# A change to a kernel

A Trainium2 kernel in raw Bass. Each change is traced through the code before it is run; then its result is given, and at the end why.

## The inputs

From the reference program:

~~~python
kernel_name = 'mk_gps_d2_gnn_r8_df8da5'
~~~

The reference program's inputs, by name, type and shape:

~~~text
x: float32 [1250, 512]
src: int32 [20000]
dst: int32 [20000]
L0_gnn_Wl0: float32 [512, 512]
L0_gnn_bl0: float32 [512]
L0_gnn_Wr0: float32 [512, 512]
L0_gnn_Wl1: float32 [512, 512]
L0_gnn_bl1: float32 [512]
L0_gnn_Wr1: float32 [512, 512]
L0_mix_w_qkv: float32 [1536, 512]
L0_mix_w_proj: float32 [512, 512]
L0_mix_b_proj: float32 [512]
L0_mix_w_q: float32 [8, 64]
L0_mix_w_k: float32 [8, 64]
L0_ffn_Wr: float32 [512, 8]
L0_ffn_br: float32 [8]
L0_ffn_W1: float32 [8, 512, 256]
L0_ffn_b1: float32 [8, 256]
L0_ffn_W2: float32 [8, 256, 512]
L0_ffn_b2: float32 [8, 512]
L1_gnn_t_emb: float32 [256]
L1_gnn_W: float32 [512, 512]
L1_gnn_b: float32 [512]
L1_gnn_Wt: float32 [256, 512]
L1_gnn_bt: float32 [512]
L1_mix_Wq: float32 [512, 512]
L1_mix_bq: float32 [512]
L1_mix_Wk: float32 [512, 512]
L1_mix_bk: float32 [512]
L1_mix_Wv: float32 [512, 512]
L1_mix_bv: float32 [512]
L1_mix_Wo: float32 [512, 512]
L1_mix_bo: float32 [512]
L1_mix_gamma: float32 [512]
L1_mix_beta: float32 [512]
L1_ffn_gate_w: float32 [64, 512]
L1_ffn_gate_b: float32 [64]
L1_ffn_w1: float32 [64, 512, 256]
L1_ffn_w3: float32 [64, 512, 256]
L1_ffn_w2: float32 [64, 256, 512]
~~~

## The kernel

This version passes the check below. Parts that the changes do not touch are left out, as marked.

~~~python
from contextlib import ExitStack
import concourse.bass as bass
from concourse import mybir
F32 = mybir.dt.float32
F16 = mybir.dt.float16
BF16 = mybir.dt.bfloat16
I32 = mybir.dt.int32
U32 = mybir.dt.uint32
ALU = mybir.AluOpType
ACT = mybir.ActivationFunctionType
AX = mybir.AxisListType
N, D, EDGES = 1250, 512, 20000
NP = 125
NT = N // NP
KD = D // 128
# ... lines 16 to 18 left out
CH = [(0, 500), (500, 500), (1000, 250)]
NC = len(CH)
# ... lines 21 to 30 left out
WSETS = 4
# ... lines 32 to 38 left out
class Products:
    def __init__(self):
        self.at, self.order, self.count = {}, [], {"act": 0, "dve": 0}
    def add(self, key, consumer):
        self.count[consumer] += 1
        self.at[key] = (len(self.order), consumer, self.count[consumer])
        self.order.append(key)
    def bank(self, key):
        return self.at[key][0] % BANKS
    def done(self, key):
        return self.at[key][0] + 1
    def used(self, key):
        return self.at[key][1:]
# ... lines 52 to 54 left out
class Moe:
    def __init__(self, name, sem, experts, blocks, gated, wring, hot, routes, rank, iota128, iota_s, rows, sums,
                 r0b, idxf, gates, expert_of, cum_i, nload, nblk, cuma, cumb, junk, bcols, shifted, idxg, idxs, idxt,
                 route_now, chosen, earlier, b1=None, b2=None):
        self.experts, self.blocks, self.gated = experts, blocks, gated
        self.width = 2 * H1N if gated else H0
        self.parts = 6 if gated else 3
        self.wring, self.hot, self.routes, self.rank = wring, hot, routes, rank
# ... lines 63 to 91 left out
def plan_products():
    pr = Products()
    def turn(ln):
        for t in range(NT):
            pr.add(("turn", ln, t), "act")
    for c in range(NC):
        pr.add(("count", c), "dve")
    pr.add(("countcol",), "dve")
    turn(0)
    for name, consumer in (("agg0", "dve"), ("h1", "act")):
        for k in range(KD):
            for c in range(NC):
                pr.add((name, k, c), consumer)
                for a, part in BETWEEN.get((name, k, c), []):
                    if part == "logit":
                        for piece in range(NC):
# ... lines 108 to 114 left out
    for k in range(KD):
        for c in range(NC):
            pr.add(("agg1", k, c), "dve")
    for k in range(KD):
        pr.add(("wmix", k), "dve")
    for t in range(NT):
        pr.add(("sage", t), "dve")
        pr.add(("mix", t), "dve")
    turn(1)
    pr.add(("route0",), "dve")
# ... lines 125 to 134 stand in the diff
    for p in range(KD):
        pr.add(("kv", p), "dve")
    for p in range(KD):
        for c in range(NC):
            pr.add(("norm", p, c), "dve")
            pr.add(("attn", p, c), "dve")
            pr.add(("agg2", p, c), "act")
# ... lines 142 to 145 left out
    turn(3)
# ... lines 147 to 153 left out
def gps_kernel(nc, x, src, dst, ident_d, same_d, head_d, before_d, iota_d, win_d, cols_d, wl0t, wr0t, wl1t, bl1, wr1t,
               wq, wqt, wk, wkt, wv, wprojt, bproj, wr, br, w1e, b1e, w2e, b2e, zeros_d,
               wg, bg, wt, bt, wq1, wk1, bk1, wv1, bv1, wo1, bo1, gamma, beta,
               gwt, gb, w1, w3, w2, xf0_d, y0_d, xf_d, out):
    pr = plan_products()
    with ExitStack() as ctx:
        def sb(name, shape, dt=F32):
            return ctx.enter_context(nc.sbuf_tensor(name, shape, dt))
        def sem(name):
            return ctx.enter_context(nc.semaphore(name))
        X = sb("X", [128, NT, D])
        XN = sb("XN", [128, NT, D])
        XNT = sb("XNT", [128, KD, N])
        AT = sb("AT", [128, NT * N])
# ... lines 168 to 170 left out
        WW = sb("W", [128, 4 * KD * D])
        W = [WW[:, i * KD * D:(i + 1) * KD * D] for i in range(4)]
        SM = sb("SM", [128, 3 * D])
        ident = sb("ident", [128, 128])
        head8 = sb("head8", [128, KD, HEADS])
        cols = sb("cols", [128, 40])
        st = sb("st", [NP, NT, 6])
        mv = sb("mv", [NP, NT, 2])
        nv = sb("nv", [NP, 4, NT])
# ... lines 180 to 189 left out
        xraw = T2[0:NP, :].rearrange("p (t d) -> p t d", t=NT)
# ... lines 191 to 195 left out
        w4 = [w.rearrange("p (k d) -> p k d", k=KD) for w in W]
# ... lines 197 to 237 left out
        colv = cols[:, 0:20].rearrange("p (a k) -> p a k", k=KD)
        lane = cols[:, 36:40]
        C_BL0, C_WQ, C_WK, C_BQ, C_TE = 0, 1, 2, 3, 4
        product_done = sem("product_done")
        act_used = sem("act_used")
        dve_used = sem("dve_used")
        used_sem = {"act": act_used, "dve": dve_used}
# ... lines 245 to 258 left out
        var_ready, std_ready, xn_ready = sem("var_ready"), sem("std_ready"), sem("xn_ready")
        L = {}
# ... lines 261 to 265 left out
        def brow(v, n=NP):
            return v.rearrange("(a d) -> a d", a=1).to_broadcast([n, v.shape[0]])
        def wview(v):
            return v.rearrange("(k p) o -> p k o", p=128)
        names = ["wl0", "wr0", "wl1", "wr1", "wqt", "wq", "cols", "wk", "wkt", "wv", "wproj", "bl1b", "bprojb",
                 "router", "br", "b1", "b2", "iota0", "before0", "wt", "bgb", "btb", "wg",
                 "wq1", "wk1", "wv1", "bk", "bv", "wo", "bo", "gamma", "beta", "same", "gw", "gb", "before", "outs"]
# ... lines 273 to 275 left out
        m0_done = sem("m0_done")
        rows_out, rows0_out = sem("rows_out"), sem("rows0_out")
        x_ready = sem("x_ready")
        z_ready, xb_ready, xg_ready = sem("z_ready"), sem("xb_ready"), sem("xg_ready")
        gcnb_ready = sem("gcnb_ready")
        exp_ready, map_ready = sem("exp_ready"), sem("map_ready")
# ... lines 282 to 287 stand in the diff
        r0 = [H1[0:NP, i * 80:(i + 1) * 80].rearrange("p (t e) -> p t e", t=NT) for i in range(6)]
        brb = H1[0:NP, 480:488]
        iota8 = sb("iota8", [NP, 8])
        def pair_of(at, width):
            return [T1[:, at + i * width:at + (i + 1) * width] for i in range(2)]
        xg, xt_, ysb = pair_of(0, D), pair_of(1024, D), pair_of(2048, D)
# ... lines 294 to 297 left out
        ones_row = ones[0:1, 0:1].to_broadcast([1, 128])
        B_H, B_X, B_TH, B_IDX, B_Y = [0, 1], [2, 3], 4, 5, [6, 7]
        def tables(at, experts, blocks):
            t, o = at
            take_ = []
            for width in (blocks, blocks, blocks, blocks, experts, experts, experts, experts, experts, experts, 12):
# ... lines 304 to 309 left out
        def routes_of(v, experts):
            return v.bitcast(BF16).rearrange("p (e t c) -> p e t c", e=experts, t=NT)
# ... lines 312 to 319 left out
        m0 = Moe("m0", sem, E0, BLOCKS0, False, wring=WW[:, :].rearrange("p (s f) -> p s f", s=WSETS),
                 hot=hot_of(H1, 512), routes=routes_of(H1[0:NP, 3900:4020], E0), rank=H1[0:NP, 4200:4280],
# ... lines 322 to 328 left out
        gcnb, bkb, bvb = SM[0:NP, 0:512], SM[0:NP, 512:1024], SM[0:NP, 1024:1536]
        btmp = T2[0:NP, 1536:2048]
        kr, vr, qc = xraw, h1r, t1c
        z16, aggc = x16, H1[:, 0:KD * N].rearrange("p (k n) -> p k n", k=KD)
        otc = XNT
# ... lines 334 to 340 left out
        m1 = Moe("m1", sem, E1, BLOCKS1, True, wring=AT[:, 0:WSETS * 3072].rearrange("p (s f) -> p s f", s=WSETS),
# ... lines 342 to 356 left out
        def _(sp):
# ... lines 358 to 365 left out
            for t in range(NT):
                sp.dma_start(xraw[:, t, :], x[t * NP:(t + 1) * NP, :]).then_inc(x_in[t], 16)
            sp.dma_start(x4[0], wview(wl0t)).then_inc(L["wl0"], 16)
            sp.dma_start(x4[1], wview(wr0t)).then_inc(L["wr0"], 16)
            sp.dma_start(cols[:, :], cols_d).then_inc(L["cols"], 16)
            sp.dma_start(w4[2], wview(wqt)).then_inc(L["wqt"], 16)
            sp.dma_start(w4[3], wview(wq)).then_inc(L["wq"], 16)
            sp.dma_start(w4[0], wview(wk)).then_inc(L["wk"], 16)
            sp.dma_start(w4[1], wview(wkt)).then_inc(L["wkt"], 16)
            sp.dma_start(routerw, wview(wr)).then_inc(L["router"], 16)
            sp.wait_ge(product_done, pr.done(("lw", 0)))
            sp.dma_start(w4[3], wview(wv)).then_inc(L["wv"], 16)
            sp.wait_ge(product_done, pr.done(("glob", 1)))
            sp.dma_start(w4[0], wview(wl1t)).then_inc(L["wl1"], 16)
            sp.dma_start(w4[1], wview(wr1t)).then_inc(L["wr1"], 16)
            sp.wait_ge(product_done, pr.done(("h1", KD - 1, NC - 1)))
            sp.dma_start(x4[0], wview(wprojt)).then_inc(L["wproj"], 16)
            sp.wait_ge(product_done, pr.done(("agg1", KD - 1, NC - 1)))
# ... lines 384 to 388 left out
            sp.wait_ge(product_done, pr.done(("mix", NT - 1)))
            sp.wait_ge(dve_used, pr.used(("mix", NT - 1))[1])
# ... lines 391 to 393 left out
            sp.dma_start(m0.b1, b1row).then_inc(L["b1"], 16)
            sp.dma_start(m0.b2, b2row.to_broadcast([128, E0 * D])).then_inc(L["b2"], 16)
            sp.dma_start(m0.iota_s, iota_d[0:NP, 0:SB]).then_inc(L["iota0"], 16)
# ... lines 397 to 409 left out
            def experts_loop(m):
                loads = 48 if m.gated else 32
                for s_ in range(WSETS):
                    expert(m, slice(s_, s_ + 1), s_)
                    if s_:
                        sp.wait_ge(m.ew_in[s_ - 1], loads)
                        sp.sem_inc(m.weights_arrived, 1)
                sp.wait_ge(m.table_ready, 1)
                with sp.Fori(1, m.experts // WSETS) as g:
                    for s_ in range(WSETS):
# ... lines 420 to 427 left out
                        sp.sem_inc(m.weights_arrived, 1)
                sp.wait_ge(m.ew_in[WSETS - 1], loads * m.experts // WSETS)
                sp.sem_inc(m.weights_arrived, 1)
            for t in range(NT):
                sp.wait_ge(xn_ready, NT + t + 1)
                sp.dma_start(xf0_d[t * NP:(t + 1) * NP, :], XN[0:NP, t, :]).then_inc(rows0_out, 16)
            experts_loop(m0)
            sp.wait_ge(m0_done, 1)
            for t in range(NT):
                sp.dma_start(XN[0:NP, t, :], y0_d[t * NP:(t + 1) * NP, :]).then_inc(x_in[t], 16)
            sp.dma_start(wt2, wview(wt)).then_inc(L["wt"], 16)
            sp.dma_start(gcnb, brow(bg)).then_inc(L["bgb"], 16)
            sp.dma_start(btmp, brow(bt)).then_inc(L["btb"], 16)
            for i, (n_, v) in enumerate((("wq1", wq1), ("wk1", wk1), ("wv1", wv1))):
                sp.dma_start(w4[1 + i], wview(v)).then_inc(L[n_], 16)
            sp.dma_start(bkb, brow(bk1)).then_inc(L["bk"], 16)
            sp.dma_start(bvb, brow(bv1)).then_inc(L["bv"], 16)
            sp.wait_ge(product_done, pr.done(("q", KD - 1, NC - 1)))
            sp.dma_start(w4[1], wview(wo1)).then_inc(L["wo"], 16)
            sp.wait_ge(product_done, pr.done(("v", NT - 1)))
            sp.dma_start(w4[2], wview(wg)).then_inc(L["wg"], 16)
            sp.dma_start(same, same_d).then_inc(L["same"], 16)
            sp.dma_start(bob, brow(bo1)).then_inc(L["bo"], 16)
            sp.wait_ge(dve_used, pr.used(("v", NT - 1))[1])
            sp.dma_start(gammab, brow(gamma)).then_inc(L["gamma"], 16)
            sp.dma_start(betab, brow(beta)).then_inc(L["beta"], 16)
            sp.wait_ge(product_done, pr.done(("gcn", NT - 1)))
# ... lines 455 to 457 left out
            sp.dma_start(m1.iota_s, iota_d[0:NP, 0:SB]).then_inc(L["before"], 16)
# ... lines 459 to 461 left out
            for t in range(NT):
                sp.wait_ge(xn_ready, 3 * NT + t + 1)
                sp.dma_start(xf_d[t * NP:(t + 1) * NP, :], XN[0:NP, t, :]).then_inc(rows_out, 16)
            experts_loop(m1)
            sp.wait_ge(rows_out, 16 * 2 * NT)
        @block.gpsimd
        def _(pool):
            pool.wait_ge(lims_cand, 1)
            nc.gpsimd.partition_all_reduce(red, cand, ER, bass.bass_isa.ReduceOp.max).then_inc(lims_red, 1)
            for m in (m0, m1):
                for rows in (m.rows, m.sums):
                    pool.dma_start(rows[N:N + SB, :], zeros_d).then_inc(m.scattered, 16)
            for t in range(NT):
# ... lines 475 to 478 left out
                nc.gpsimd.tensor_scalar(b, XN[0:NP, t, :], XSCALE, None, ALU.mult).then_inc(pstep, 1)
                pool.wait_ge(pstep, t + 1)
                nc.gpsimd.tensor_tensor(x16[1][:, t, :], b, x16[0][:, t, :], ALU.subtract).then_inc(x16_rest, 1)
            def gather(m, j):
                pool.sem_inc(m.pool_passed, 1)
# ... lines 484 to 486 left out
            def block_loop(m, rows_there):
# ... lines 488 to 495 left out
                with pool.Fori(0, pair_count(pool, m)) as i:
                    for j in range(2):
# ... lines 498 to 502 left out
                        pool.sem_inc(m.pool_passed, 1)
                        nc.gpsimd.indirect_dma_start(
                            out=m.sums, out_offset=bass.IndirectOffsetOnAxis(ap=m.idxs[j], axis=0), in_=ysb[j],
                            in_offset=None, compute_op=ALU.add if m.gated else ALU.bypass).then_inc(m.scattered, 16)
                pairs = pair_count(pool, m)
# ... lines 508 to 513 stand in the diff
            pool.wait_ge(act_used, pr.used(("turn", 2, NT - 1))[1])
            for t in range(NT):
                pool.wait_ge(z_rest, t + 1)
                nc.gpsimd.tensor_tensor(XN[0:NP, t, :], XN[0:NP, t, :], bob, ALU.add).then_inc(xb_ready, 1)
            pool.wait_ge(L["beta"], 16)
            pool.wait_ge(gcnb_ready, 1)
            nc.gpsimd.tensor_tensor(gcnb, gcnb, betab, ALU.add).then_inc(gcnb_ready, 1)
# ... lines 521 to 526 stand in the diff
            return lo, row_count(eng, w)
        def row_count(eng, w):
            return eng.value_load(limi[:, NT + w:NT + w + 1], min_val=2, max_val=ER)
        def take(eng, key):
            eng.wait_ge(product_done, pr.done(key))
            return psum[pr.bank(key)]
        @block.scalar
        def _(act):
            step = [0]
            def link(ins):
                step[0] += 1
                ins.then_inc(astep, 1)
                act.wait_ge(astep, step[0])
            def roots(ln):
                act.wait_ge(var_ready, ln + 1)
                nc.scalar.activation(nv[:, 1, :], nv[:, 0, :], ACT.Sqrt).then_inc(std_ready, 1)
            def turned(ln):
                for t in range(NT):
                    p = take(act, ("turn", ln, t))
                    nc.scalar.activation(XNT[:, :, t * NP:(t + 1) * NP],
                                         p[:, 0:KD * NP].rearrange("p (k n) -> p k n", k=KD), ACT.Copy
                                         ).then_inc(act_used, 1)
            def block_loop(m):
# ... lines 550 to 565 left out
                for counter in (m.x_moved, m.h_moved, m.silu_done if m.gated else m.h_made):
                    act.sem_inc(counter, CREDIT)
# ... lines 568 to 574 left out
                        move_x(j, i * 2 + (j + 3 + CREDIT))
            def copy_window(w, to, counter):
                for g in range(3):
                    n4 = min(4, NT - 4 * g)
                    nc.scalar.activation(to[:, 4 * g:4 * g + n4, w * NP:(w + 1) * NP],
# ... lines 580 to 585 stand in the diff
            for w in range(NT):
                act.wait_ge(window_done, w + 1)
                copy_window(w, atv, window_copied)
                act.wait_ge(window_rest, w + 1)
                copy_window(w, atl, rest_copied)
            turned(0)
            act.wait_ge(L["cols"], 16)
            for a in range(2):
                act.wait_ge(soft_in, a + 1)
                nc.scalar.activation(prob, prob, ACT.Exp, bias=sx[:, 4:5], scale=SCALE, accum_out=sx[:, 5:6]
                                     ).then_inc(soft_out, 1)
            for o in range(KD):
                for c, (c0, cn) in enumerate(CH):
                    p = take(act, ("h1", o, c))
                    nc.scalar.activation(t2c[:, o, c0:c0 + cn], p[:, 0:cn], ACT.Relu, bias=colv[:, C_BL0, o:o + 1]
                                         ).then_inc(act_used, 1)
            act.wait_ge(scale_ready, 1)
            for t in range(NT):
                p = take(act, ("h1rows", t))
                nc.scalar.activation(hid16[0][:, t, :], p[0:NP, :], ACT.Copy, scale=hscale[0:NP, :]
# ... lines 606 to 608 left out
            block_loop(m0)
# ... lines 610 to 612 left out
            for j in range(KD * NC):
                o, (c0, cn) = j // NC, CH[j % NC]
                act.wait_ge(q_in, j + 1)
                nc.scalar.activation(staged[j % 4][:, 0:cn], qc[:, o, c0:c0 + cn], ACT.Exp).then_inc(exp_ready, 1)
            for t in range(NT):
                act.wait_ge(q_in, KD * NC + t + 1)
                nc.scalar.activation(staged[t % 4][0:NP, :], kr[:, t, :], ACT.Exp).then_inc(exp_ready, 1)
            act.wait_ge(product_done, pr.done(("kv", KD - 1)))
            act.wait_ge(stage, S_Z)
            for t in range(NT):
                nc.scalar.activation(z16[0][:, t, :], XN[0:NP, t, :], ACT.Copy, scale=cnts[:, t:t + 1]
                                     ).then_inc(z_ready, 1)
            for k in range(KD):
                for c, (c0, cn) in enumerate(CH):
                    p = take(act, ("agg2", k, c))
                    nc.scalar.activation(aggc[:, k, c0:c0 + cn], p[:, 0:cn], ACT.Copy, scale=1 / XSCALE).then_inc(act_used, 1)
# ... lines 629 to 631 left out
            for g in range(2):
                p = take(act, ("gate", g))
                nc.scalar.activation(g1[0][:, 320 * g:320 * g + 320], p[0:NP, 0:320], ACT.Sigmoid).then_inc(act_used, 1)
            block_loop(m1)
        @block.vector
        def _(dve):
            step = [0]
            def link(ins):
                step[0] += 1
                ins.then_inc(dstep, 1)
                dve.wait_ge(dstep, step[0])
# ... lines 643 to 651 left out
            def rsqrt_var(count):
                link(V.tensor_scalar(nv[:, 0, :], mv[:, :, 1], EPS, None, ALU.add))
                V.tensor_copy(nv[:, 3, :], nv[:, 0, :]).then_inc(var_ready, 1)
# ... lines 655 to 668 left out
            def finish_norm(count):
                dve.wait_ge(dstep, stat_done[0])
                for t in range(NT):
                    last = V.bn_aggr(mv[:, t, :], st[:, t, :])
                link(last)
                rsqrt_var(count)
            def normalize(rows, to):
                for t in range(NT):
                    V.tensor_scalar(to[0:NP, t, :], rows[:, t, :], mv[:, t, 0:1], nv[:, 2, t:t + 1],
                                    ALU.subtract, ALU.mult).then_inc(xn_ready, 1)
            def sum_before(m, mask):
                e = m.experts
# ... lines 681 to 687 left out
                dve.sem_inc(stage, 1)
            def block_table(m, layer, most, gate=None):
                p = take(dve, ("load" + layer,))
                V.tensor_scalar(m.nload, p[:, 0:m.experts], float(most), None, ALU.min).then_inc(dve_used, 1)
                dve.wait_ge(dve_used, pr.used(("load" + layer,))[1])
                link(V.tensor_scalar(m.nblk, m.nload, float(SB), 1.0, ALU.is_gt, ALU.add))
                for i in range(2, -(-most // SB)):
                    link(V.scalar_tensor_tensor(out=m.nblk, in0=m.nload, scalar=float(SB * i), in1=m.nblk,
# ... lines 696 to 698 left out
                for i in range((m.experts - 1).bit_length()):
                    V.tensor_copy(then[:, 0:1 << i], now[:, 0:1 << i])
                    link(V.tensor_tensor(then[:, 1 << i:], now[:, 1 << i:], now[:, 0:m.experts - (1 << i)], ALU.add))
                    now, then = then, now
                link(V.tensor_copy(m.cum_i, now[0:1, :]))
                for h in range(2):
                    ex, done, first, past = (m.bcols[:, 4 * h + i:4 * h + i + 1] for i in range(4))
                    b = lane[:, h:h + 1]
                    link(V.tensor_scalar(m.junk, now, b, 0.0, ALU.is_le, ALU.add, accum_out=ex))
                    link(V.scalar_tensor_tensor(out=m.junk, in0=now, scalar=b, in1=m.nblk, op0=ALU.is_le,
                                                op1=ALU.mult, accum_out=done))
                    link(V.tensor_tensor(first, b, done, ALU.subtract))
                    link(V.tensor_scalar(past, ex, float(m.experts), float(64 * SB), ALU.is_ge, ALU.mult))
                    link(V.scalar_tensor_tensor(out=first, in0=first, scalar=float(SB), in1=past, op0=ALU.mult,
                                                op1=ALU.add))
# ... lines 714 to 725 stand in the diff
                    link(V.tensor_copy(m.routes[:, :, :, 4], gate))
                    link(V.tensor_tensor(gate, gate, m.routes[:, :, :, 4], ALU.subtract))
                    link(V.tensor_copy(m.routes[:, :, :, 5], gate))
                p = take(dve, ("table" + layer,))
                V.tensor_copy(m.r0b, p[0:NP, 0:m.blocks])
                V.tensor_copy(m.expert_of, p[0:1, 256:256 + m.blocks]).then_inc(dve_used, 1)
                dve.wait_ge(dve_used, pr.used(("table" + layer,))[1])
            def block_loop(m):
                for counter in (m.onehot_made, m.index_ready, m.y_scaled) + ((m.h_made,) if m.gated else ()):
                    dve.sem_inc(counter, CREDIT)
                dve.sem_inc(m.table_ready, 1)
                def one_hot(j, n, b):
                    dve.wait_ge(m.index_found, n - 2)
                    e = dve.value_load(m.expert_of[:, b], min_val=0, max_val=m.experts - 1)
# ... lines 740 to 742 left out
                    V.tensor_copy(m.route_now[j].rearrange("p (t c) -> p t c", c=m.parts),
                                  m.routes[:, bass.ds(e, 1), :, :].rearrange("p a t c -> p (a t) c"))
                    dve.wait_ge(m.shift_done, n - CREDIT)
                    V.tensor_tensor(m.hot[j], m.iota128.rearrange("p (a s) -> p a s", a=1).to_broadcast([NP, NT, SB]),
                                    m.shifted[j].rearrange("p (t a) -> p t a", a=1).to_broadcast([NP, NT, SB]),
                                    ALU.is_equal).then_inc(m.onehot_made, 1)
                def indices(j, n, b):
# ... lines 750 to 756 left out
                    V.scalar_tensor_tensor(out=m.idxt[:, 3:4], in0=m.idxt[:, 1:2], scalar=float(NP),
                                           in1=m.idxt[:, 0:1], op0=ALU.mult, op1=ALU.add).then_inc(m.index_step, 1)
                    dve.wait_ge(m.index_step, k * 3 - 1)
                    V.scalar_tensor_tensor(out=m.idxt[:, 3:4], in0=m.idxt[:, 2:3], scalar=lane[:, 3:4],
                                           in1=m.idxt[:, 3:4], op0=ALU.mult, op1=ALU.add).then_inc(m.index_step, 1)
                    dve.wait_ge(m.index_step, k * 3)
                    V.tensor_scalar(m.idxf[:, b], m.idxt[:, 3:4], lane[:, 2:3], None, ALU.add)
                    V.tensor_scalar(m.idxg[j], m.idxt[:, 3:4], lane[:, 2:3], None, ALU.add
# ... lines 765 to 817 left out
            dve.wait_ge(lims_red, 1)
            link(V.tensor_scalar(limf[:, 0:NT], red[0:1, 0:NT], -1.0, float(ER), ALU.mult, ALU.add))
            link(V.tensor_scalar(limf[:, 0:NT], limf[:, 0:NT], float(ER - 2), None, ALU.min))
            link(V.tensor_scalar(limf[:, NT:], limf[:, 0:NT], 2.0, None, ALU.add))
            link(V.tensor_tensor(limf[:, NT:], limf[:, NT:], red[0:1, NT:], ALU.max))
# ... lines 823 to 829 stand in the diff
            for w in range(NT):
                lo, count = following
                def make_row(i):
                    r = nc.s_assert_within(lo + i, 0, ER - 1)
                    for h in range(CPR):
# ... lines 835 to 844 left out
            for c, (c0, cn) in enumerate(CH):
                p = take(dve, ("count", c))
                V.tensor_copy(rcnt[:, c0:c0 + cn], p[:, 0:cn]).then_inc(dve_used, 1)
            p = take(dve, ("countcol",))
            V.tensor_copy(cntc, p[0:NP, 0:NT]).then_inc(dve_used, 1)
            dve.wait_ge(dve_used, pr.used(("countcol",))[1])
            dve.wait_ge(L["cols"], 16)
            link(V.tensor_reduce(bigf[:, 0:1], rcnt[0:1, :], AX.X, ALU.max))
            V.tensor_scalar(big[:, 0:1], bigf[:, 0:1], float(EXACT16), None, ALU.is_gt).then_inc(big_ready, 1)
            link(V.tensor_scalar(rcnt, rcnt, 1.0, None, ALU.max))
            link(V.reciprocal(rcnt, rcnt))
            dve.wait_ge(L["cols"], 16)
# ... lines 857 to 865 left out
            def additive(a, part):
                if part == "lw":
                    p = take(dve, ("lw", a))
                    V.tensor_copy(lw, p[:, 0:KD * 8].rearrange("p (k h) -> p k h", k=KD)).then_inc(dve_used, 1)
                elif part == "logit":
                    for c, (c0, cn) in enumerate(CH):
                        p = take(dve, ("logit", a, c))
                        V.tensor_copy(prob[:, c0:c0 + cn], p[0:8, 0:cn]).then_inc(dve_used, 1)
                    dve.wait_ge(dve_used, pr.used(("logit", a, NC - 1))[1])
# ... lines 875 to 885 left out
                elif part == "glob":
# ... lines 887 to 889 left out
                    dve.wait_ge(dve_used, pr.used(("glob", a))[1])
# ... lines 891 to 905 left out
            for k in range(KD):
                for c, (c0, cn) in enumerate(CH):
                    dve.wait_ge(act_used, pr.used(("h1", k, c))[1])
# ... lines 909 to 917 left out
            dve.wait_ge(dve_used, pr.used(("spread",))[1])
# ... lines 919 to 934 left out
            for k in range(KD):
                p = take(dve, ("wmix", k))
                V.tensor_tensor(w4[2][:, k, :], w4[2][:, k, :], p[:, :], ALU.add).then_inc(dve_used, 1)
            dve.wait_ge(dve_used, pr.used(("wmix", KD - 1))[1])
            dve.sem_inc(stage, 1)
            dve.wait_ge(L["bl1b"], 16)
            dve.wait_ge(L["bprojb"], 16)
            for t in range(NT):
# ... lines 943 to 946 left out
                dve.wait_ge(dve_used, pr.used(("sage", t))[1])
# ... lines 948 to 951 left out
                dve.wait_ge(dve_used, pr.used(("mix", t))[1])
# ... lines 953 to 961 left out
            dve.wait_ge(dve_used, pr.used(("route0",))[1])
# ... lines 963 to 969 left out
            V.tensor_tensor(mask0, iota8[:, :].rearrange("p (a e) -> p a e", a=1).to_broadcast([NP, NT, E0]),
                            l8[:, :, 0:1].to_broadcast([NP, NT, E0]), ALU.is_equal).then_inc(mask_ready, 1)
            dve.wait_ge(mask_ready, 1)
            dve.wait_ge(L["before0"], 16)
            sum_before(m0, mask0.rearrange("p t e -> p (t e)"))
            p = take(dve, ("pos0",))
            V.tensor_scalar(r0[4], p[0:NP, 0:80].rearrange("p (t e) -> p t e", t=NT), 1.0, None, ALU.add
                            ).then_inc(dve_used, 1)
            dve.wait_ge(dve_used, pr.used(("pos0",))[1])
            link(V.tensor_tensor(m0.rank.rearrange("p (e t) -> p t e", t=NT), r0[4], mask0, ALU.mult))
            V.tensor_scalar(m0.rank, m0.rank, -1.0, None, ALU.add)
            dve.wait_ge(L["iota0"], 16)
            block_table(m0, "0", N)
            dve.wait_ge(L["b2"], 16)
            block_loop(m0)
            for t in range(NT):
                dve.wait_ge(x_in[t], 48)
                summed[t] = mark(V.tensor_tensor(X[0:NP, t, :], X[0:NP, t, :], XN[0:NP, t, :], ALU.add))
# ... lines 988 to 993 left out
            normalize(X[0:NP], XN)
            link(V.tensor_scalar(cntc, cntc, 1.0, None, ALU.add))
            V.tensor_copy(nv[:, 0, :], cntc).then_inc(var_ready, 1)
            dve.wait_ge(std_ready, 4)
            link(V.reciprocal(cntc, nv[:, 1, :]))
            newton(nv[:, 0, :], cntc, nv[:, 1, :])
            link(V.tensor_tensor(tmpd, diag[0], diag[1], ALU.add))
            link(V.tensor_tensor(tmpd, tmpd, ident[0:NP, 0:NP].rearrange("p (a n) -> p a n", a=1)
                                 .to_broadcast([NP, NT, NP]), ALU.add))
            link(V.tensor_copy(diag[0], tmpd))
            V.tensor_scalar(cnts, cntc, XSCALE, None, ALU.mult)
            dst_last = [mark(V.tensor_tensor(diag[1], tmpd, diag[0], ALU.subtract))]
            dve.wait_ge(dstep, dst_last[0])
            dve.sem_inc(stage, 1)
            dve.wait_ge(L["wt"], 16)
# ... lines 1009 to 1021 stand in the diff
                p = take(dve, ("q", o, c))
                V.tensor_scalar(qc[:, o, c0:c0 + cn], p[:, 0:cn], colv[:, C_BQ, o:o + 1], None, ALU.add
                                ).then_inc(dve_used, 1)
                dve.wait_ge(dve_used, pr.used(("q", o, c))[1])
                dve.sem_inc(q_in, 1)
                dve.wait_ge(exp_ready, j + 1)
                b = staged[j % 4][:, 0:cn]
# ... lines 1029 to 1034 stand in the diff
                p = take(dve, ("k", t))
                V.tensor_tensor(kr[:, t, :], p[0:NP, :], bkb, ALU.add).then_inc(dve_used, 1)
                dve.wait_ge(dve_used, pr.used(("k", t))[1])
                dve.sem_inc(q_in, 1)
                p = take(dve, ("v", t))
                V.tensor_tensor(vr[:, t, :], p[0:NP, :], bvb, ALU.add).then_inc(dve_used, 1)
                dve.wait_ge(exp_ready, KD * NC + t + 1)
# ... lines 1042 to 1046 left out
            for k in range(KD):
                p = take(dve, ("kv", k))
                V.tensor_tensor(kvb[:, k, :], p[:, 0:128], same, ALU.mult)
                V.tensor_scalar(ksb[:, k, :], same, p[:, 128:129], None, ALU.mult).then_inc(dve_used, 1)
            for t in range(NT):
                dve.wait_ge(z_ready, t + 1)
                V.scalar_tensor_tensor(out=z16[1][:, t, :], in0=XN[0:NP, t, :], scalar=cnts[:, t:t + 1],
                                       in1=z16[0][:, t, :], op0=ALU.mult, op1=ALU.subtract).then_inc(z_rest, 1)
            for k in range(KD):
                for c, (c0, cn) in enumerate(CH):
                    p = take(dve, ("norm", k, c))
                    j = k * NC + c
                    b = staged[j % 4][:, 0:cn]
                    if j >= 4:
                        dve.wait_ge(dve_used, pr.used(("attn", (j - 4) // NC, (j - 4) % NC))[1])
                    V.tensor_scalar(b, p[:, 0:cn], 1e-6, None, ALU.max).then_inc(dve_used, 1)
                    dve.wait_ge(dve_used, pr.used(("norm", k, c))[1])
                    link(V.reciprocal(b, b))
                    p = take(dve, ("attn", k, c))
                    V.tensor_tensor(otc[:, k, c0:c0 + cn], p[:, 0:cn], b, ALU.mult).then_inc(dve_used, 1)
            for t in range(NT):
                p = take(dve, ("out", t))
                dve.wait_ge(xb_ready, t + 1)
                summed[t] = mark(V.tensor_tensor(yr[:, t, :], p[0:NP, :], XN[0:NP, t, :], ALU.add))
                dve.wait_ge(dstep, summed[t])
                dve.sem_inc(dve_used, 1)
# ... lines 1073 to 1078 left out
            for t in range(NT + 2):
                if t < NT:
                    centred[t] = mark(V.scalar_tensor_tensor(out=yr[:, t, :], in0=yr[:, t, :], scalar=mv[:, t, 0:1],
# ... lines 1082 to 1086 left out
                if 1 <= t <= NT:
                    u = t - 1
                    dve.wait_ge(dstep, centred[u])
                    dve.wait_ge(dve_used, pr.used(("gcn", u))[1])
# ... lines 1091 to 1102 left out
            dve.wait_ge(act_used, pr.used(("gate", 1))[1])
# ... lines 1104 to 1150 left out
            dve.wait_ge(dve_used, pr.used(("pos", 1))[1])
# ... lines 1152 to 1158 left out
        def _(pe):
# ... lines 1160 to 1167 left out
            def turn(ln, between=None):
                for t in range(NT):
                    if between:
                        between(t)
                    pe.wait_ge(xn_ready, NT * ln + t + 1)
# ... lines 1173 to 1176 left out
                    last.then_inc(product_done, 1)
            def gather_piece(name, halves, k, c):
                p = bank((name, k, c))
                c0, cn = CH[c]
                def add(half, t, counts, start=False, stop=False):
                    return mm(p[:, 0:cn], half[0:NP, t, k * 128:(k + 1) * 128], counts[:, t, c0:c0 + cn],
                              start=start, stop=stop, skip_group_check=True)
# ... lines 1184 to 1191 left out
                add(halves[1], 0, atv, stop=True).then_inc(product_done, 1)
            def additive(a, part):
                wn, wt_ = (w4[3], w4[2]) if a == 0 else (w4[0], w4[1])
                if part == "lw":
# ... lines 1196 to 1202 left out
                    last.then_inc(product_done, 1)
                elif part == "logit":
                    pe.wait_ge(dve_used, pr.used(("lw", a))[1])
                    for c, (c0, cn) in enumerate(CH):
# ... lines 1207 to 1210 left out
                        last.then_inc(product_done, 1)
                elif part == "alpha":
# ... lines 1213 to 1217 left out
                    last.then_inc(product_done, 1)
                elif part == "ctx":
                    pe.wait_ge(dve_used, pr.used(("alpha", a))[1])
# ... lines 1221 to 1225 left out
                    last.then_inc(product_done, 1)
                elif part == "glob":
                    pe.wait_ge(L["wqt" if a == 0 else "wkt"], 16)
                    pe.wait_ge(dve_used, pr.used(("ctx", a))[1])
# ... lines 1230 to 1234 left out
                    last.then_inc(product_done, 1)
            def tile_product(key, terms, width=D, inc=True):
# ... lines 1237 to 1245 left out
                last.then_inc(product_done, 1)
            def cols_product(key, terms, o, c):
                p = bank(key)
                c0, cn = CH[c]
                n = len(terms) * KD
                i = 0
                for a, w in terms:
                    for k in range(KD):
                        last = mm(p[:, 0:cn], w[:, k, o * 128:(o + 1) * 128], a[:, k, c0:c0 + cn], start=(i == 0),
                                  stop=(i == n - 1))
                        i += 1
                last.then_inc(product_done, 1)
            def ranks(m, key, at, width):
                p = bank(key)[0:NP, 0:width]
                mm(p, before16, m.chosen[:, at:at + width], start=True, stop=False)
                mm(p, ones16.to_broadcast([NP, NP]), m.earlier[:, at:at + width], start=False, stop=True
                   ).then_inc(product_done, 1)
            def load_and_table(m, layer):
                p = bank(("load" + layer,))[:, 0:m.experts]
                mm(p, ones16.to_broadcast([NP, 128]), m.chosen[:, (NT - 1) * m.experts:], start=True, stop=False)
                mm(p, ones16.to_broadcast([NP, 128]), m.earlier[:, (NT - 1) * m.experts:], start=False, stop=True
                   ).then_inc(product_done, 1)
                pe.wait_ge(stage, S_TABLE0 if m is m0 else S_TABLE1)
# ... lines 1269 to 1276 left out
                last.then_inc(product_done, 1)
            def block_loop(m):
                for counter in (m.index_found, m.x_turned, m.h_done, m.h_turned, m.y_done):
                    pe.sem_inc(counter, CREDIT)
# ... lines 1281 to 1356 left out
            pe.sem_inc(onehot_free, CPR)
# ... lines 1358 to 1397 left out
            for c, (c0, cn) in enumerate(CH):
# ... lines 1399 to 1403 left out
                last.then_inc(product_done, 1)
            p = bank(("countcol",))
            pe.wait_ge(dve_used, pr.used(("count", NC - 1))[1])
            for t in range(NT):
                last = mm(p[0:NP, t:t + 1], rcnt[0:1, t * NP:(t + 1) * NP], ones[0:1, :], start=True, stop=True)
            last.then_inc(product_done, 1)
# ... lines 1410 to 1414 left out
            pe.wait_ge(act_used, pr.used(("turn", 0, NT - 1))[1])
# ... lines 1416 to 1420 left out
            pe.wait_ge(dve_used, pr.used(("agg0", KD - 1, NC - 1))[1])
# ... lines 1422 to 1428 left out
            pe.wait_ge(act_used, pr.used(("h1", KD - 1, NC - 1))[1])
            pe.wait_ge(top_ready, 1)
            nc.tensor.transpose(bank(("top",))[0:1, 0:128], top, ident[:, :]).then_inc(product_done, 1)
            pe.wait_ge(dve_used, pr.used(("top",))[1])
            mm(bank(("spread",))[:, 0:1], ones_row, toprow, start=True, stop=True).then_inc(product_done, 1)
            for t in range(NT):
# ... lines 1435 to 1438 left out
                last.then_inc(product_done, 1)
            pe.wait_ge(dve_used, pr.used(("h1rows", NT - 1))[1])
            for k in range(KD):
                for c in range(NC):
                    gather_piece("agg1", hid16, k, c)
            pe.wait_ge(map_ready, 3)
            pe.wait_ge(L["wv"], 16)
            for k in range(KD):
                p = bank(("wmix", k))
                for a in range(KD):
                    last = mm(p[:, :], w4[3][:, a, k * 128:(k + 1) * 128], x4[0][:, a, :], start=(a == 0),
                              stop=(a == KD - 1))
                last.then_inc(product_done, 1)
            pe.wait_ge(dve_used, pr.used(("wmix", KD - 1))[1])
            pe.wait_ge(L["wl1"], 16)
            pe.wait_ge(L["wr1"], 16)
            for t in range(NT):
                tile_product(("sage", t), [(t1c, w4[0]), (t2c, w4[1])])
                tile_product(("mix", t), [(XNT, w4[2])])
            def route(t):
# ... lines 1459 to 1462 left out
                pe.wait_ge(act_used, pr.used(("turn", 1, t))[1])
                for k in range(KD):
                    last = mm(p[0:NP, t * 8:(t + 1) * 8], XNT[:, k, t * NP:(t + 1) * NP], routerw[:, k, :],
                              start=(k == 0), stop=(k == KD - 1))
                return last
            turn(1, lambda t: route(t - 4) if t >= 4 else None)
            for t in range(NT - 4, NT):
                last = route(t)
            last.then_inc(product_done, 1)
            pe.wait_ge(stage, S_MASK0)
            ranks(m0, ("pos0",), 0, NT * E0)
# ... lines 1474 to 1489 stand in the diff
                tile_product(("k", t), [(XNT, w4[2])])
                tile_product(("v", t), [(XNT, w4[3])])
            pe.wait_ge(q_ready, 2 + KD * NC + NT)
            for k in range(KD):
                p = bank(("kv", k))
# ... lines 1495 to 1500 left out
                last.then_inc(product_done, 1)
            pe.wait_ge(dve_used, pr.used(("kv", KD - 1))[1])
            for k in range(KD):
                for c, (c0, cn) in enumerate(CH):
                    mm(bank(("norm", k, c))[:, 0:cn], ksb[:, k, :], qc[:, k, c0:c0 + cn], start=True, stop=True
                       ).then_inc(product_done, 1)
                    mm(bank(("attn", k, c))[:, 0:cn], kvb[:, k, :], qc[:, k, c0:c0 + cn], start=True, stop=True
                       ).then_inc(product_done, 1)
# ... lines 1509 to 1511 left out
                    gather_piece("agg2", z16, k, c)
            pe.wait_ge(dve_used, pr.used(("attn", KD - 1, NC - 1))[1])
            pe.wait_ge(L["wo"], 16)
            for t in range(NT):
                tile_product(("out", t), [(otc, w4[1])])
            pe.wait_ge(act_used, pr.used(("agg2", KD - 1, NC - 1))[1])
            pe.wait_ge(L["wg"], 16)
            for t in range(NT):
                tile_product(("gcn", t), [(aggc, w4[2])])
            def gate(t):
# ... lines 1522 to 1527 left out
                pe.wait_ge(act_used, pr.used(("turn", 3, t))[1])
                for k in range(KD):
                    last = mm(p[0:NP, j * E1:(j + 1) * E1], XNT[:, k, t * NP:(t + 1) * NP], gwv[:, k, :],
                              start=(k == 0), stop=(k == KD - 1))
                if j == 4:
                    last.then_inc(product_done, 1)
            turn(3, lambda t: gate(t - 4) if 4 <= t < 8 else None)
# ... lines 1535 to 1541 left out
def kernel(x, src, dst, **w):
# ... lines 1543 to 1551 left out
    lane = np.arange(128)
    same = (lane[:, None] // HD == lane[None, :] // HD).astype(np.float32)
    head = (np.arange(D)[:, None] // HD == np.arange(HEADS)[None, :]).astype(np.float32)
    before = (np.arange(NP)[:, None] < np.arange(NP)[None, :]).astype(np.float32)
# ... lines 1556 to 1563 left out
    cols = np.concatenate(col + [np.zeros((128, 18), np.float32), lanes], 1)
# ... lines 1565 to 1593 left out
~~~

## The check

Each version is built for the chip and then run in the instruction-level simulator with its race detector on. The run must end, and the outputs must be finite and agree with the reference within bounds. A version can fail by a data race, a semaphore race, a deadlock, NaN or inf, wrong values, a read of memory that it has not written, or a refusal by the build. The simulator fills memory that was never written with NaN and refuses most reads of bytes that still belong to an earlier tile.

## Change 1, to the kernel above

~~~diff
--- before.py
+++ after.py
@@ -125,10 +125,10 @@
     for what in ("pos0", "load0", "table0"):
         pr.add((what,), "dve")
     turn(2)
-    pr.add(("time",), "dve")
     for o in range(KD):
         for c in range(NC):
             pr.add(("q", o, c), "dve")
+    pr.add(("time",), "dve")
     for t in range(NT):
         pr.add(("k", t), "dve")
         pr.add(("v", t), "dve")
@@ -282,6 +282,7 @@
         soft_in, soft_out = sem("soft_in"), sem("soft_out")
         q_in, q_ready = sem("q_in"), sem("q_ready")
         mask_ready = sem("mask_ready")
+        routes_filled, norm0_ready = sem("routes_filled"), sem("norm0_ready")
         stage = sem("stage")
         S_WMIX, S_MASK0, S_TABLE0, S_Z, S_LAST, S_TABLE1 = 1, 2, 3, 4, 5, 6
         routerw = SM[:, 1280:1312].rearrange("p (k e) -> p k e", k=KD)
@@ -508,6 +509,15 @@
                 pool.wait_ge(m.scattered, pairs * 32 + 16 * CREDIT)
                 pool.wait_ge(m.gathered[0], pairs * 16 + 32)
                 pool.wait_ge(m.gathered[1], pairs * 16 + 16)
+            def fill_routes(m):
+                nc.gpsimd.tensor_copy(m.routes[:, :, :, 0], lane[0:NP, 0:1].to_broadcast([NP, NT * m.experts])
+                                      .rearrange("p (e t) -> p e t", t=NT)).then_inc(routes_filled, 1)
+                for t in range(NT):
+                    nc.gpsimd.memset(m.routes[:, :, t, 1], float(t)).then_inc(routes_filled, 1)
+                nc.gpsimd.memset(m.routes[:, :, :, 2], 1.0).then_inc(routes_filled, 1)
+            pool.wait_ge(L["cols"], 16)
+            pool.wait_ge(product_done, pr.done(("agg1", KD - 1, NC - 1)))
+            fill_routes(m0)
             block_loop(m0, (rows0_out, 16 * NT))
             pool.sem_inc(m0_done, 1)
             pool.wait_ge(L["bo"], 16)
@@ -521,6 +531,8 @@
             pool.wait_ge(gcnb_ready, 2)
             for t in range(NT):
                 nc.gpsimd.tensor_tensor(X[0:NP, t, :], X[0:NP, t, :], gcnb, ALU.add).then_inc(xg_ready, 1)
+            pool.wait_ge(product_done, pr.done(("agg2", KD - 1, NC - 1)))
+            fill_routes(m1)
             block_loop(m1, (rows_out, 16 * 2 * NT))
         def limits(eng, w):
             lo = eng.value_load(limi[:, w:w + 1], min_val=0, max_val=ER - 2)
@@ -580,6 +592,10 @@
                                          psum[3 * (w % 2) + g][0:NP, 0:n4 * NP].rearrange("p (a n) -> p a n", n=NP),
                                          ACT.Copy).then_inc(counter, 1)
             roots(0)
+            act.wait_ge(norm0_ready, 1)
+            for t in range(NT):
+                nc.scalar.activation(XN[0:NP, t, :], xraw[:, t, :], ACT.Identity, bias=nv[:, 3, t:t + 1],
+                                     scale=nv[:, 2, t:t + 1]).then_inc(xn_ready, 1)
             act.wait_ge(xn_ready, NT)
             for t in range(NT):
                 nc.scalar.activation(x16[0][:, t, :], XN[0:NP, t, :], ACT.Copy, scale=XSCALE).then_inc(x16_ready, 1)
@@ -714,12 +730,7 @@
                     link(V.tensor_scalar(ex, ex, float(m.experts - 1), None, ALU.min))
                 dve.sem_inc(stage, 1)
                 V.tensor_copy(m.iota128, m.iota_s)
-                V.tensor_copy(m.routes[:, :, :, 0], lane[0:NP, 0:1].to_broadcast([NP, NT * m.experts]).rearrange(
-                    "p (e t) -> p e t", t=NT))
-                for t in range(NT):
-                    V.memset(m.routes[:, :, t, 1], float(t))
-                last = V.memset(m.routes[:, :, :, 2], 1.0)
-                link(last)
+                dve.wait_ge(routes_filled, (NT + 2) * (1 if m is m0 else 2))
                 if gate is not None:
                     link(V.tensor_copy(m.routes[:, :, :, 3], gate))
                     link(V.tensor_tensor(gate, gate, m.routes[:, :, :, 3], ALU.subtract))
@@ -823,7 +834,8 @@
             link(V.tensor_tensor(limf[:, NT:], limf[:, NT:], limf[:, 0:NT], ALU.subtract))
             V.tensor_copy(limi, limf).then_inc(lims_ready, 1)
             norm(xraw, 1, wait_x=True)
-            normalize(xraw, XN)
+            link(V.tensor_tensor(nv[:, 3, :], mv[:, :, 0], nv[:, 2, :], ALU.mult))
+            V.tensor_scalar(nv[:, 3, :], nv[:, 3, :], -1.0, None, ALU.mult).then_inc(norm0_ready, 1)
             dve.wait_ge(lims_ready, 1)
             base = 0
             following = limits(dve, 0)
@@ -1009,13 +1021,6 @@
             for k in range(2):
                 last = V.tensor_copy(tones[:, k, :], colv[:, C_TE, k:k + 1].to_broadcast([128, NP]))
             last.then_inc(map_ready, 1)
-            dve.wait_ge(L["bgb"], 16)
-            dve.wait_ge(L["btb"], 16)
-            link(V.tensor_tensor(gcnb, gcnb, btmp, ALU.add))
-            p = take(dve, ("time",))
-            V.tensor_tensor(gcnb, gcnb, p[0:NP, :], ALU.add).then_inc(dve_used, 1)
-            dve.wait_ge(dve_used, pr.used(("time",))[1])
-            dve.sem_inc(gcnb_ready, 1)
             for j in range(KD * NC):
                 o, c = divmod(j, NC)
                 c0, cn = CH[c]
@@ -1029,6 +1034,13 @@
                 link(V.tensor_scalar(b, b, 1.0, None, ALU.min))
                 V.scalar_tensor_tensor(out=qc[:, o, c0:c0 + cn], in0=qc[:, o, c0:c0 + cn], scalar=0.0, in1=b,
                                        op0=ALU.max, op1=ALU.add).then_inc(q_ready, 1)
+            dve.wait_ge(L["bgb"], 16)
+            dve.wait_ge(L["btb"], 16)
+            link(V.tensor_tensor(gcnb, gcnb, btmp, ALU.add))
+            p = take(dve, ("time",))
+            V.tensor_tensor(gcnb, gcnb, p[0:NP, :], ALU.add).then_inc(dve_used, 1)
+            dve.wait_ge(dve_used, pr.used(("time",))[1])
+            dve.sem_inc(gcnb_ready, 1)
             dve.wait_ge(L["bk"], 16)
             dve.wait_ge(L["bv"], 16)
             for t in range(NT):
@@ -1474,16 +1486,17 @@
             load_and_table(m0, "0")
             block_loop(m0)
             turn(2)
+            for o in range(KD):
+                for c in range(NC):
+                    if o == c == 0:
+                        pe.wait_ge(L["wq1"], 16)
+                        pe.wait_ge(act_used, pr.used(("turn", 2, NT - 1))[1])
+                    cols_product(("q", o, c), [(XNT, w4[1])], o, c)
             pe.wait_ge(map_ready, 4)
             p = bank(("time",))
             for k in range(2):
                 last = mm(p[0:NP, :], tones[:, k, :], wt2[:, k, :], start=(k == 0), stop=(k == 1))
             last.then_inc(product_done, 1)
-            for o in range(KD):
-                for c in range(NC):
-                    if o == c == 0:
-                        pe.wait_ge(L["wq1"], 16)
-                    cols_product(("q", o, c), [(XNT, w4[1])], o, c)
             pe.wait_ge(L["wk1"], 16)
             pe.wait_ge(L["wv1"], 16)
             for t in range(NT):
~~~

### Trace

1. Hunks in diff order.
   - `plan_products`: `("time",)` moves behind the 12 `q` products, so PSUM bank numbers and `product_done`/`dve_used` numbers shift.
   - Two new semaphores: `routes_filled` and `norm0_ready`.
   - Pool: `fill_routes(m)` writes parts 0, 1 and 2 of `m.routes`. For m0 it runs after `agg1`, for m1 after `agg2`.
   - ACT: ten `Identity` activations go from `xraw` to `XN` and increment `xn_ready`.
   - `block_table`: the DVE fills and their `link(last)` go, and a wait on `routes_filled` comes in.
   - DVE: `normalize(xraw, XN)` becomes two small ops on `nv[:, 3, :]` plus `norm0_ready`.
   - DVE: the `gcnb` group moves from before the q loop to after it.
   - PE: `time` moves behind `q`, and a wait on `act_used` for turn 2 is added.

2. Product order. The plan gives turn 2, q(0,0) to q(3,2), time, then k/v. PE issues `turn(2)`, twelve `cols_product`, `time`, then k(t), v(t). DVE takes the q's for j = 0..11, then `("time",)`, then k and v. All three agree. `done` and `used` are computed from the same plan, so the first q has the dve count `time` used to have, and `time` has the count after q(3,2). The increments occur in that order: one per q op, one for `time`.

3. Can the moved group deadlock? PE needs `map_ready` 4 before `time`. `last.then_inc(map_ready, 1)` stands before the DVE q loop, so it does not depend on `time`. DVE waits for `time` only after taking every q, and PE issues `time` after q(3,2) without needing k. Pool waits for `gcnb_ready` 1 after its `xb_ready` adds. Those adds need `z_rest`, which DVE produces after kv, and the `gcnb` group precedes that. No cycle appears.

4. Does q read a complete `XNT`? q(0,0) reads all 1250 columns, written by ten ACT copies. The new `pe.wait_ge(act_used, pr.used(("turn", 2, NT - 1))[1])` requires the tenth one. That closes it directly.

5. Are the operands of `time` alive longer now?
   - `btmp` is `T2[0:NP, 1536:2048]`, the same bytes as `kr[:, 3, :]` because `kr = xraw` is T2. The first `kr` write comes after `link(V.tensor_tensor(gcnb, gcnb, btmp, ALU.add))`, so the read is complete.
   - `gcnb` is SM 0:512; `bkb` and `bvb` are 512:1536. They are disjoint.
   - `qc = t1c` is now written before `time` reads `tones` and `wt2`. The definitions of `tones`, `wt2`, `staged` and `t1c` are left out, so an overlap cannot be shown either way.
   - The wo1 DMA into `w4[1]` waits for q(3,2), and `time` names only `tones` and `wt2`. No printed overwrite results.

6. ACT normalization. DVE forms `nv3 = mean * nv2` under `link`, then `nv3 *= -1` with `norm0_ready`. ACT computes `scale*in + bias` = x·r − m·r, the same normalization. The Trainium skill allows per-partition pointer operands for scale and bias, and `nv[:, 2, t:t+1]` and `nv[:, 3, t:t+1]` have NP partitions. `Identity` is a cheap function, and the wiring in fp32 costs only rounding. The earlier use of `nv[:, 3, :]` is inside the rsqrt and Newton work of `norm`, which precedes on DVE. The body of `norm` is left out, but the removed `normalize` also read `nv[:, 2, :]` straight after it.

7. Can ACT and DVE wait on each other here? `roots(0)` needs `var_ready` 1, which DVE gives without ACT. DVE then needs `std_ready`, finishes r and gives `norm0_ready`. ACT waits for that only after `roots(0)`. No cycle.

8. `xn_ready`. ACT gives 1..10. The next `normalize` on DVE gives 11..20, and it lies behind sage and mix, whose operands pass through turn 0. So no wait for t + 1 or NT can be met by the DVE group. ACT then waits for `xn_ready` NT before reading XN for `x16[0]`, so its own write and read are separated. Should `x16` share bytes with `xraw`, that same wait ends every `xraw` read first. ACT's view of the x DMAs comes through DVE's `norm(xraw, 1, wait_x=True)` and `norm0_ready`.

9. `fill_routes` counts. One copy, ten memsets and one memset make 12 increments; `(NT + 2) * 1` = 12. After m1 there are 24, and the wait is 24. Each wait needs every increment of its group, and the second group is behind m0's whole Pool loop, so neither wait can be met by a different set.

10. Shapes and engine. m0: E0 = 8, so 8·10·3 bf16 = 480 bytes = 120 fp32 columns, which is `H1[0:NP, 3900:4020]`. The copy source is `[NP, 80]` seen as `p e t`, matching `m.routes[:, :, :, 0]`. `lane` is `cols[:, 36:40]`, and Pool waits for `L["cols"]`. The values 0..124, 0..9 and 1 are exact in bf16. Operands are in SBUF, so Pool's lack of a PSUM port does not matter. The twelve instructions write disjoint elements and none reads another's output, so the skill's warning about Q7 cores not being mutually ordered is not triggered.

11. Removed `link(last)`: it also covered `V.tensor_copy(m.iota128, m.iota_s)`. Is `iota128` still complete before `one_hot`? For m0 (`gate is None`) the next DVE ops are the copies to `r0b` and `expert_of`, the latter with `dve_used`, then `dve.wait_ge(dve_used, ...)`. DVE is a strict FIFO, and the wait is on a later DVE instruction, as the old link was. For m1 the gate links come too. Closed.

12. Are m0's route bytes free early? Pool writes after `agg1(3,2)`, where the old code wrote in `block_table`. Printed H1 users in between are `r0` (0:480), `brb` (480:488), `hot` from 512 and `rank` (4200:4280). With 1250 columns per `hot` entry in bf16 (10·128·2 bytes = 640 fp32), two end at 1792 if packed. None touches 3900:4020. The SP lines after the same `agg1` wait (384 to 388) and the sage/mix bodies are left out. `x_in[t]` reaches 48 at y0, so there is an unprinted second load of x. If its target were `h1r`, tile 7 would cross these bytes; no printed line says so.

13. m1's routes: the definition is left out. The printed wait on `agg2(3,2)` ends PE's reads of `z16`, `qc` and `AT`. DVE's later `dve.wait_ge(routes_filled, 24)` orders Pool's parts before parts 3 to 5 and before every route read. The Pool fill precedes `block_loop(m1)` and needs nothing DVE gives after that wait.

14. Weighing. Counts, product order, the numerics and the removed link all close. The riskiest access is Pool's early write of `H1[0:NP, 3900:4020]`: its wait on `agg1(3,2)` closes the earlier reads by PE, while later tenants are visible only in part. The second risk is the longer life of `tones` and `wt2` past the first `qc` write. No printed line makes either a fault, so the forecast is a pass with a race as the main alternative.

Verdict before the run: it passes the check (chance of passing: 66 in 100).

### Result

The version passed the check.

## Why change 1 passed

A near version failed with a data race:

~~~text
RaceCondition: Single-core race (core 0)
READ(XNT) without proper synchronization with prior op WRITE(XNT) which is Activation instruction #176, but this READ is only synchronized with Activation instructions through #175.
Prior Instruction I-1044 : ACT Activation wait:S[product_done]>=118 out=[dt.float32@XNT_set+375:[[5000, 128], [1250, 4], [1, 125]]] in=[dt.float32@ps5_set:[[512, 128], [1, 500]], 0, 1, 0] func=ActivationFunctionType.Copy  update:S[act_used]++1
[cut]
~~~

From that version to this one:

~~~diff
--- before.py
+++ after.py
@@ -1491,4 +1491,5 @@
                     if o == c == 0:
                         pe.wait_ge(L["wq1"], 16)
+                        pe.wait_ge(act_used, pr.used(("turn", 2, NT - 1))[1])
                     cols_product(("q", o, c), [(XNT, w4[1])], o, c)
             pe.wait_ge(map_ready, 4)
~~~

The risky place is the move of the q products ahead of `pe.wait_ge(map_ready, 4)`. `q(0,0)` now follows `turn(2)` at once and reads `XNT` columns 0 to 499, which are the ACT copies of tiles 0 to 3.

The near version differs only in lacking `pe.wait_ge(act_used, pr.used(("turn", 2, NT - 1))[1])`. Its message names the missed write. I-1044 writes from offset 375, so it is tile 3 (3·125), and it is Activation #176, while the read was ordered only through #175, tile 2.

That #175 likely comes from bank reuse. `product_done>=118` makes tile 3's product index 117, so q(0,0) has index 124. With eight banks, its bank was last used by index 116, tile 2. The added wait requires tile 9's copy, so every q chunk is ordered.

In the old kernel, `pe.wait_ge(map_ready, 4)` stood before q. DVE passes `dve.wait_ge(std_ready, 4)` before that increment, and likely ACT gives that count after `turned(2)`. The ACT lines are left out.

The deciding rule comes from the message and code: a wait for a freed PSUM bank reaches only as far as that bank's earlier reader on the engine's count, not to the later copies that write other SBUF tiles of the next product. The unguarded form on a chip was not run.

The trace in hindsight. The forecast was right. Step 4 decided it by quoting the added wait, but it is false in "q(0,0) reads all 1250 columns": `a[:, k, c0:c0 + cn]` with c = 0 reads 500 columns, tiles 0 to 3. All 1250 are read over the three chunks. Step 14 ranked the early route fill and `tones`/`wt2` as the main risks, and did not say that q had lost its place behind `map_ready`. Steps 5, 12 and 13 leaned on left-out definitions; step 12 guessed the `hot` layout and a load into `h1r`. Its "1250 columns per `hot` entry" is also false: `[NP, NT, SB]` with SB = 128 is 10·128 = 1280 bf16 elements, though its 640 fp32 and the end at 1792 are right. The pass settles those doubts for the simulator only. The counts in steps 8 and 9, 11 to 20 and 12 to 24, hold.

To carry over. When products are moved ahead of a semaphore wait, list what that wait ordered indirectly, and check every SBUF tile the first moved product reads against its own wait, since PSUM bank reuse may cover only some of them.
